# A change to a kernel

A Trainium2 kernel in raw Bass. Each change is traced through the code before it is run; then its result is given, and at the end why.

## The inputs

The reference program's inputs, by name, type and shape:

~~~text
L0_attn_x: float32 [2, 2048, 256]
L0_attn_WQ: float32 [256, 256]
L0_attn_bQ: float32 [256]
L0_attn_WK: float32 [256, 256]
L0_attn_bK: float32 [256]
L0_attn_WV: float32 [256, 256]
L0_attn_bV: float32 [256]
L0_attn_WO: float32 [256, 256]
L0_attn_bO: float32 [256]
L0_attn_rel_pos_table: float32 [1023, 16]
L0_ffn_Wr: float32 [48, 256]
L0_ffn_W1: float32 [48, 4, 256, 256]
L0_ffn_b1: float32 [48, 4, 256]
L0_ffn_W2: float32 [48, 4, 256, 64]
L0_ffn_b2: float32 [48, 4, 64]
~~~

## The kernel

This version passes the check below. Parts that the changes do not touch are left out, as marked.

~~~python
import concourse.bass as bass
from concourse import mybir
from contextlib import ExitStack
F32 = mybir.dt.float32
BF16 = mybir.dt.bfloat16
F16 = mybir.dt.float16
U32 = mybir.dt.uint32
ALU = mybir.AluOpType
ACT = mybir.ActivationFunctionType
AX = mybir.AxisListType
P = 128
B, T, D = 2, 2048, 256
H, DK = 16, 16
NT = B * T
TILES = NT // P
DT = D // P
MAXLEN = 512
E, S, M = 48, 4, 256
KO = D // S
CAP = int(1.5 * NT / E)
EPS = 1e-5
HG = 4
GROUPS = B * H // HG
QB = 512
# ... lines 25 to 28 left out
C = len(SPLIT_Q)
ROWS = C * DK
MROWS = 3
BAND = 5 * P
MASKED = -60000.0
NEG = -1.0e30
# ... lines 35 to 40 stand in the diff
def wait(eng, sem, count):
    if isinstance(count, int) and count <= 0:
        return
    eng.wait_ge(sem, count)
def hold(eng, sem, count, passed):
    if isinstance(count, int) and count <= 0:
        return
    eng.wait_ge(sem, count)
    if not isinstance(count, int):
        eng.sem_inc(passed, 1)
def moe_layer(nc, x, WQ, bQ, WK, bK, WV, bV, WO, bO, table, Wr, W1, b1, W2, b2, out):
    ctx = ExitStack()
    with ctx:
        def sb_in(stack):
            return lambda name, shape, dt: stack.enter_context(nc.sbuf_tensor(name, shape, dt))
        def sem(name):
            return ctx.enter_context(nc.semaphore(name))
        def dram(name, shape, dt):
            return nc.dram_tensor(name, shape, dt, kind="Internal").ap()
        sb = sb_in(ctx)
        q_dram = dram("q_split", [B * H, DK, C, T], BF16)
        k_dram = dram("k_split", [B * H, DK, C, T], BF16)
        v_dram = dram("v_groups", [GROUPS, P, KT * HG * 32], F32)
        m_dram = dram("row_max", [GROUPS * NQB, MROWS * HG * 4, P], BF16)
        bias_dram = dram("bias_parts", [H, 2, 768], F16)
# ... lines 66 to 98 stand in the diff
        x_loaded = [s["x_loaded0"], s["x_loaded1"]]
        split_stored = [s["split_stored0"], s["split_stored1"]]
        v_stored = [s["v_stored0"], s["v_stored1"]]
# ... lines 102 to 105 left out
        att_stored = [s["att_stored0"], s["att_stored1"]]
        at_loaded = [s["at_loaded0"], s["at_loaded1"]]
        xr_loaded = [s["xr_loaded0"], s["xr_loaded1"]]
# ... lines 109 to 120 stand in the diff
            bqk = sp_("bqk", [P, 4], F32)
            bV_b = sp_("bV_b", [P, D], F32)
            tabT = sp_("tabT", [H, MAXLEN], F32)
            far = sp_("far", [H, 1], F32)
# ... lines 125 to 132 left out
            v_st = sp_("v_st", [P, 2, 4, 4, HG, 32], F32)
        with ExitStack() as st:
            sa = sb_in(st)
            Qs = sa("Qs", [P, 2, HG, T], BF16)
            Ks = sa("Ks", [P, 2, HG, T], BF16)
# ... lines 138 to 145 left out
            m_parts = sa("m_parts", [P, MROWS, HG * 4], BF16)
            m_rows = sa("m_rows", [MROWS * HG * 4, P], BF16)
            o_sb = sa("o_sb", [P, QB], F32)
            recip = sa("recip", [P, 16], F32)
# ... lines 150 to 165 stand in the diff
        top_f = sc("top_f", [P, P], F32)
        up_v = sc("up_v", [E, 2, P], F32)
        rev = sc("rev", [E, 2, P], F32)
        tr = sc("tr", [P, 4, E], F32)
# ... lines 170 to 177 left out
        idx_c = sc("idx_c", [P, NBUF, 1], U32)
        xg = sc("xg", [P, NBUF, D], F32)
        xgT = sc("xgT", [P, 2, DT, P], F32)
        hid = sc("hid", [P, 2, 2 * S, P], F32)
# ... lines 182 to 192 stand in the diff
                         W1[bass.ds(e, 1)].rearrange("e s (t p) m -> p (e s t) m", p=P)).then_inc(w_loaded[n], 16)
# ... lines 194 to 200 stand in the diff
                sp.dma_start(w_nat[:, n, :, :], w.rearrange("(t p) i -> p t i", p=P)).then_inc(loaded_w, 16)
            sp.dma_start(wr_nat[:, :], Wr).then_inc(loaded_w, 16)
            sp.dma_start(tab_nat[:, :, :],
# ... lines 204 to 209 stand in the diff
            for dst, b in ((bV_b, bV), (bO_b, bO)):
                sp.dma_start(dst[:, :], b.rearrange("(a n) -> a n", a=1).to_broadcast([P, D])).then_inc(loaded_w, 16)
            def load_x(n, u):
                sp.dma_start(x_sb[:, u], x.rearrange("b t d -> (b t) d")[bass.ds(n * QB, QB), :].rearrange(
# ... lines 214 to 216 left out
            sp.wait_ge(s["bias_step"], 9)
            sp.dma_start(bias_dram[:, :, :], wide_h[:, :, :]).then_inc(s["bias_stored"], 16)
            sp.dma_start(biasr_dram[:, :], wide_r[:, :]).then_inc(s["bias_stored"], 16)
            sp.wait_ge(s["bias_stored"], 32)
            for part in range(2):
                sp.dma_start(biask_dram[:, part], bass.AP(
                    bias_dram.tensor, part * 768 + P, [[2 * 768, H], [-1, P], [1, BAND]])
# ... lines 224 to 229 stand in the diff
                    t0 = (2 * i + u) * QB
                    for j in range(4):
                        sp.wait_ge(s["s3_done"], 4 * n + j + 1)
                        dst = (q_dram, k_dram)[j // 2]
                        dst = dst[b * H + 8 * (j % 2):b * H + 8 * (j % 2) + 8, :, :, bass.ds(t0, QB)].rearrange(
                            "h d c t -> (h d) c t")
                        src = parts[:, j % 2]
# ... lines 237 to 254 left out
            store_pair(1, 1, False)
            for u in range(2):
# ... lines 257 to 262 stand in the diff
                                 src[bass.ds(p * H + hg * HG, HG), :, :, c * QB:(c + 1) * QB].rearrange(
                                     "h d c t -> (d c) h t")).then_inc(qk_loaded[p][c], 16)
            def load_bias_q(hg, p):
                sp.dma_start(bq_sb[:, p, :, :], biasq_dram[bass.ds(hg * HG, HG)].rearrange("h p c -> p h c")
# ... lines 267 to 273 left out
            def max_rows(g, p, qb):
# ... lines 275 to 279 left out
                sp.dma_start(Qs[ROWS:ROWS + MROWS, p, :, qb * QB:(qb + 1) * QB],
                             m_dram[bass.ds(unit, 1)].rearrange("u (s h i) t -> (u s) h (i t)", s=MROWS, h=HG)
                             ).then_inc(mrow_loaded[qb], 16)
# ... lines 283 to 290 stand in the diff
            def phase(g, hg, p):
                static = isinstance(g, int)
                has_before, has_next, has_two_on = not (static and g == 0), not (static and g == GROUPS - 1), \
# ... lines 294 to 307 left out
                if has_two_on:
                    sp.wait_ge(s["negmax_done"], NQB * g + NQB)
                    load_bias_q(hg + 1, p)
# ... lines 311 to 317 stand in the diff
                    if c == 0:
                        load_bias_q(0, p)
# ... lines 320 to 328 left out
            phase(6, 3, 0)
            phase(7, 3, 1)
# ... lines 331 to 355 stand in the diff
            with sp.Fori(0, E // NBUF - 1) as i:
# ... lines 357 to 392 stand in the diff
                        for j in range(4):
                            t = 4 * (2 * i + u + 4 * b) + j
                            pool.wait_ge(s["s2_done"], t + 1)
                            nc.gpsimd.tensor_tensor(parts[:, j % 2, 2], rest[:, j % 2], parts[:, j % 2, 1],
                                                    ALU.subtract).then_inc(s["s3_done"], 1)
            def split_max(unit):
                step = 4 * unit
                wait(pool, s["m_turned"], unit)
# ... lines 401 to 407 left out
                pool.wait_ge(s["msplit"], step + 3)
# ... lines 409 to 411 left out
            for u in range(2):
# ... lines 413 to 430 stand in the diff
            pool.wait_ge(s["wexp"], 2)
            nc.gpsimd.partition_all_reduce(allred[:, 1], pexp[:, :], P, bass.bass_isa.ReduceOp.add).then_inc(s["allmax"], 1)
            def gather(e, n):
                nc.gpsimd.tensor_copy(idx_c[:, n, :], idx[:, bass.ds(e, 1)]).then_inc(s["idx_copied"], 1)
                hold(pool, s["idx_copied"], e + 1, s["pool_passed"])
                nc.gpsimd.indirect_dma_start(
                    out=xg[:, n], out_offset=None, in_=x1_dram,
                    in_offset=bass.IndirectOffsetOnAxis(ap=idx_c[:, n, :], axis=0)).then_inc(gathered[n], 16)
            def scatter(e, n):
                hold(pool, s["y2_scaled"], e + 1, s["pool_passed"])
                nc.gpsimd.indirect_dma_start(
                    out=acc_dram, out_offset=bass.IndirectOffsetOnAxis(ap=idx_c[:, n, :], axis=0),
                    in_=y_sb[:, n % 2], in_offset=None, compute_op=ALU.add).then_inc(s["scattered"], 16)
# ... lines 444 to 452 stand in the diff
                    gather(NBUF * i + NBUF + n, n)
# ... lines 454 to 456 left out
        def _(act):
            for slot in range(2):
                act.sem_inc(split_stored[slot], 48)
# ... lines 460 to 473 left out
            def exps(g, qb):
                for kt in range(4 * (qb + 1)):
                    step = GROUP_STEPS * g + SCORE_STEPS[qb] + kt
# ... lines 477 to 490 left out
            group(7)
# ... lines 492 to 520 stand in the diff
                for j in range(2 * S):
# ... lines 522 to 526 left out
                                         ACT.Gelu, bias=b1_c[:, n, j:j + 1]).then_inc(s["gelu_done"], 1)
# ... lines 528 to 540 stand in the diff
                V.tensor_copy(dst[:, :, :].rearrange("p t o -> p (t o)"), ps[:, n, :]).then_inc(turned_copied, 1)
            dve.wait_ge(turned, 5)
            V.tensor_copy(WrT[:, :, :].rearrange("p t e -> p (t e)"), ps[:, 4, 0:DT * E]).then_inc(turned_copied, 1)
            dve.wait_ge(turned, 6)
            V.tensor_copy(b1T[:, :].rearrange("p (n j) -> p j n", j=2),
                          ps[:, 5, 0:E * S * 2].rearrange("p (j n) -> p j n", j=2)).then_inc(turned_copied, 1)
            dve.wait_ge(turned, 7)
            V.tensor_copy(tabT[:, :], ps[0:H, 6, :]).then_inc(s["bias_step"], 1)
            V.memset(wide[:, :], 0.0).then_inc(s["bias_step"], 1)
            dve.wait_ge(s["bias_step"], 2)
            V.tensor_scalar(wide[:, P:P + MAXLEN], tabT[:, :], tabT[:, MAXLEN - 1:MAXLEN], None, ALU.subtract
                            ).then_inc(s["bias_step"], 1)
            dve.wait_ge(s["bias_step"], 3)
            V.tensor_copy(wide_h[:, 0, :], wide[:, 0:768]).then_inc(s["bias_step"], 1)
            dve.wait_ge(s["bias_step"], 4)
            V.tensor_tensor(wide_h[:, 1, :], wide[:, 0:768], wide_h[:, 0, :], ALU.subtract).then_inc(s["bias_step"], 1)
            dve.wait_ge(s["bias_step"], 5)
            V.memset(wide[:, 0:P], NEG).then_inc(s["bias_step"], 1)
            V.memset(wide_h[:, 0, 0:P], MASKED).then_inc(s["bias_step"], 1)
# ... lines 560 to 567 stand in the diff
                dve.sem_inc(v_stored[u], 16)
            for b in range(B):
                with dve.Fori(0, 2) as i:
                    for u in range(2):
# ... lines 572 to 585 left out
                        for tt in range(4):
                            if tt % 2 == 0:
                                dve.wait_ge(s["v_ready"], 2 * n + tt // 2 + 1)
                            if tt == 0:
                                dve.wait_ge(v_stored[u], 16 + 16 * (i + 2 * b))
                            V.tensor_tensor(v_st[:, u, :, tt, :, 0:DK],
                                            ps[:, 6 + tt // 2, (tt % 2) * D:(tt % 2 + 1) * D].rearrange(
# ... lines 593 to 598 stand in the diff
                lo = max(0, i - 4 * c - 3)
                width = (i - 4 * c - lo + 1) * P
                for h in range(HG):
# ... lines 602 to 606 left out
                    dst = mpart[:, qb % 2, h, i_, c:c + 1]
# ... lines 608 to 670 left out
            with dve.Fori(0, 3) as i:
                schedule(du, (1 + 2 * i, 1))
                schedule(du, (2 + 2 * i, 0))
# ... lines 674 to 711 stand in the diff
                tv, ti = top_v[0:64 + E, 8 * r:8 * r + 8], top_i[0:64 + E, 8 * r:8 * r + 8]
# ... lines 713 to 781 left out
            for n in range(NBUF):
                e = E - NBUF + n
                if e + 1 < E:
# ... lines 785 to 802 stand in the diff
            pe.wait_ge(zeroed, 2)
            pe.wait_ge(consts, 3)
            pe.wait_ge(loaded_w, 16 * 10)
            for n in range(4):
                for it in range(DT):
                    for ot in range(DT):
                        last = tp(ps[:, n, it * D + ot * P:it * D + (ot + 1) * P],
                                  w_nat[:, n, ot, it * P:(it + 1) * P], ident[:, :])
                last.then_inc(turned, 1)
            for it in range(DT):
                last = tp(ps[:, 4, it * E:(it + 1) * E], wr_nat[:, it * P:(it + 1) * P], ident[0:E, 0:E])
            last.then_inc(turned, 1)
            pe.wait_ge(s["loaded_b1"], 16)
            for j in range(2):
                for r in range(2):
                    last = tp(ps[:, 5, (2 * j + r) * 96:(2 * j + r + 1) * 96], b1_nat[:, r, j::2], ident[0:96, 0:96])
            last.then_inc(turned, 1)
            for r in range(4):
                last = tp(ps[0:H, 6, r * P:(r + 1) * P], tab_nat[:, r, :], ident[:, :])
# ... lines 822 to 824 left out
            for b in range(B):
                with pe.Fori(0, 2) as i:
                    for u in range(2):
                        n = 2 * i + u + 4 * b
                        pe.wait_ge(x_loaded[u], 16 * (i + 2 * b) + 16)
                        for it in range(DT):
                            for a in range(4):
                                last = tp(ps[:, it, a * P:(a + 1) * P], x_sb[:, u, a, it * P:(it + 1) * P], ident[:, :])
                            last.then_inc(s["xT_ready"], 1)
                        pe.wait_ge(s["xT_copied"], 2 * n + 2)
                        for j in range(4):
                            pe.wait_ge(s["q32_done"], QFREE + 4 * (n - 1) + j + 1)
                            for it in range(DT):
                                last = mm(ps[:, 2 + j, :], lhsT=WT[:, j // 2, it, (j % 2) * P:(j % 2 + 1) * P],
# ... lines 839 to 942 left out
            def attended(i):
# ... lines 944 to 964 stand in the diff
                    pe.wait_ge(s["x1_copied"], 2 * i + u + 1)
# ... lines 966 to 986 stand in the diff
            pe.wait_ge(s["top_sel"], 1)
            def turn_tokens(e, n):
# ... lines 989 to 991 left out
                for it in range(DT):
                    last = tp(ps[:, 0, it * P:(it + 1) * P], xg[:, n, it * P:(it + 1) * P], ident[:, :])
                last.then_inc(s["xg_turned"], 1)
            def hidden(e, n):
                pe.wait_ge(w_loaded[n], 12 * (e - n) + 48)
                pe.wait_ge(s["xg_copied"], e + 1)
                for sl in range(S):
                    for j in range(2):
                        m = 2 * sl + j
                        for it in range(DT):
                            last = mm(ps[:, 2 + 2 * (n % 2) + m // 4, (m % 4) * P:(m % 4 + 1) * P],
                                      lhsT=w1_sb[:, n, sl, it, :].rearrange("p (c j) -> p c j", j=2)[:, :, j],
                                      rhs=xgT[:, n % 2, it, :], start=it == 0, stop=it == DT - 1)
                    if sl % 2 == 1:
                        last.then_inc(s["h_ready"], 1)
            def outputs(e, n):
# ... lines 1008 to 1014 stand in the diff
                        last = mm(bank[:, sl * KO:(sl + 1) * KO], lhsT=hid[:, n % 2, 2 * sl + j, :],
                                  rhs=w2_sb[:, n, sl, j * KO:(j + 1) * KO], start=False,
                                  stop=j == 1, skip_group_check=True)
                last.then_inc(s["y2_ready"], 1)
            turn_tokens(0, 0)
# ... lines 1020 to 1038 stand in the diff
def kernel(**inputs):
    import numpy as np
# ... lines 1041 to 1052 left out
~~~

## The check

Each version is built for the chip and then run in the instruction-level simulator with its race detector on. The run must end, and the outputs must be finite and agree with the reference within bounds. A version can fail by a data race, a semaphore race, a deadlock, NaN or inf, wrong values, a read of memory that it has not written, or a refusal by the build. The simulator fills memory that was never written with NaN and refuses most reads of bytes that still belong to an earlier tile.

## Change 1, to the kernel above

~~~diff
--- before.py
+++ after.py
@@ -35,6 +35,10 @@
 WLEN = 1152
 HALF = NT // 2
 NBUF = 4
+PAIR = 2 * P
+PAIRS = T // PAIR
+FBUF, FT = 4, 4
+CHUNKS = TILES // FT
 QFREE, VFREE = 4, 4
 SCORE_STEPS = [0, 4, 12, 24]
 GROUP_STEPS = 40
@@ -66,33 +70,34 @@
         biasr_dram = dram("bias_reversed", [H, WLEN], F32)
         biask_dram = dram("bias_by_key", [H, 2, P, BAND], F16)
         biasq_dram = dram("bias_by_query", [H, P, 1024], F32)
-        att_dram = dram("attended", [GROUPS, T, HG * DK], F32)
+        att_dram = dram("attended", [B, T, D], F32)
+        b2_dram = dram("b2_split", [E, 3, D], BF16)
         x1_dram = dram("normed", [NT, D], F32)
         acc_dram = dram("summed", [NT, D], F32)
         ps = ctx.enter_context(nc.psum_tensor("banks", [P, 8, 512], F32))
         ident = sb("ident", [P, P], F32)
         identb = sb("identb", [P, P], BF16)
         identh = sb("identh", [P, P], F16)
-        ones_row = sb("ones_row", [1, P], F32)
+        ones_rows = sb("ones_rows", [3, P], BF16)
         WOT = sb("WOT", [P, DT, D], F32)
         WrT = sb("WrT", [P, DT, E], F32)
         bO_b = sb("bO_b", [P, D], F32)
         b1T = sb("b1T", [P, E * S * 2], F32)
         w1_sb = sb("w1_sb", [P, NBUF, S, DT, M], F32)
         w2_sb = sb("w2_sb", [P, NBUF, S, 2 * KO], F32)
-        b2_sb = sb("b2_sb", [1, NBUF, D], F32)
-        names = """loaded_w loaded_b1 zeroed consts turned turned_copied ln_aggr fin_aggr dve_passed pool_passed pe_passed bias_step bias_stored
+        b2_sb = sb("b2_sb", [3, NBUF, D], BF16)
+        names = """v_cleared loaded_w loaded_b1 loaded_b2 b2_step b2_stored zeroed consts turned turned_copied ln_aggr fin_aggr dve_passed pool_passed pe_passed bias_step bias_stored
             x_loaded0 x_loaded1 xT_ready xT_copied qk_ready q32_done s1_done rest_done s2_done s3_done split_stored0
             split_stored1 v_ready v_copied v_stored0 v_stored1 pads
             biasq_loaded0 biasq_loaded1 group_loaded0 group_loaded1 mrow_stored
             s_ready exp_done max_ready max_done negmax_done msplit m_turned m_copied
             pv_done o_copied o_turned recip_done att_done att_stored0 att_stored1
-            at_loaded0 at_loaded1 xr_loaded0 xr_loaded1 at_turned at_copied y_ready ln_step std_done x1_done
-            x1_stored0 x1_stored1 x1_turned x1_copied lg_ready lg_copied xb_done
+            at_loaded0 at_loaded1 xr_loaded0 xr_loaded1 at_turned at_copied y_ready std_done x1_done
+            x1_stored0 x1_stored1 acc_copied res_done ln_stats ln_rstd var_done x1_turned x1_copied lg_ready lg_copied xb_done
             top_step top_moved top_conv top_turned top_sel allmax wexp
             w_loaded0 w_loaded1 w_loaded2 w_loaded3 idx_copied gathered0 gathered1 gathered2 gathered3 small_copied
             xg_turned xg_copied h_ready gelu_done y2_ready y2_scaled scattered
-            acc_loaded0 acc_loaded1 fin_step fin_std fin_done fin_stored0 fin_stored1""".split()
+            acc_loaded0 acc_loaded1 acc_loaded2 acc_loaded3 fin_bn fin_var fin_rstd fin_std fin_done fin_stored""".split()
         s = {n: sem(n) for n in names}
         loaded_w, zeroed, consts = s["loaded_w"], s["zeroed"], s["consts"]
         turned, turned_copied = s["turned"], s["turned_copied"]
@@ -109,12 +114,14 @@
         x1_stored = [s["x1_stored0"], s["x1_stored1"]]
         w_loaded = [s[f"w_loaded{n}"] for n in range(NBUF)]
         gathered = [s[f"gathered{n}"] for n in range(NBUF)]
-        acc_loaded = [s["acc_loaded0"], s["acc_loaded1"]]
-        fin_stored = [s["fin_stored0"], s["fin_stored1"]]
+        acc_loaded = [s[f"acc_loaded{n}"] for n in range(FBUF)]
         with ExitStack() as st:
             sp_ = sb_in(st)
             w_nat = sp_("w_nat", [P, 4, DT, D], F32)
             wr_nat = sp_("wr_nat", [E, D], F32)
+            b2_nat = sp_("b2_nat", [E, D], F32)
+            b2_rest = sp_("b2_rest", [E, D], F32)
+            b2_parts = sp_("b2_parts", [E, 3, D], BF16)
             b1_nat = sp_("b1_nat", [96, 2, M], F32)
             tab_nat = sp_("tab_nat", [P, 4, H], F32)
             WT = sp_("WT", [P, 3, DT, D], F32)
@@ -150,16 +157,18 @@
             att = sa("att", [P, 2, 4, HG * DK], F32)
         st = ctx.enter_context(ExitStack())
         sc = sb_in(st)
-        at_in = sc("at_in", [P, 2, 4, HG * DK], F32)
-        xr = sc("xr", [P, 2, D], F32)
-        xb = sc("xb", [P, 2, D], F32)
-        atT = sc("atT", [P, 2, DT, P], F32)
-        res = sc("res", [P, 2, D], F32)
-        x1 = sc("x1", [P, 2, D], F32)
-        x1T = sc("x1T", [P, 2, DT, P], F32)
-        stats = sc("stats", [P, 2, 6], F32)
-        mv = sc("mv", [P, 2, 2], F32)
-        std = sc("std", [P, 2, 2], F32)
+        at_in = sc("at_in", [P, 2, 2, D], F32)
+        xr = sc("xr", [P, 2, 2, D], F32)
+        xb = sc("xb", [P, 2, 2, D], F32)
+        atT = sc("atT", [P, 2, DT, PAIR], F32)
+        res = sc("res", [P, 2, 2, D], F32)
+        x1 = sc("x1", [P, 2, 2, D], F32)
+        x1T = sc("x1T", [P, 2, DT, PAIR], F32)
+        stats = sc("stats", [P, 4, 6], F32)
+        mv = sc("mv", [P, 4, 2], F32)
+        var = sc("var", [P, 4], F32)
+        std = sc("std", [P, 4], F32)
+        rstd = sc("rstd", [P, 4], F32)
         logits = sc("logits", [P, HALF], F32)
         top_v = sc("top_v", [P, P], F32)
         top_i = sc("top_i", [P, P], U32)
@@ -182,11 +191,13 @@
         b1_c = sc("b1_c", [P, NBUF, 2 * S], F32)
         gate_c = sc("gate_c", [P, NBUF, 1], F32)
         y_sb = sc("y_sb", [P, 2, D], F32)
-        fin_in = sc("fin_in", [P, 2, D], F32)
-        fin_out = sc("fin_out", [P, 2, D], F32)
-        fstats = sc("fstats", [P, 2, 6], F32)
-        fmv = sc("fmv", [P, 2, 2], F32)
-        fstd = sc("fstd", [P, 2, 2], F32)
+        fin_in = sc("fin_in", [P, FBUF, FT, D], F32)
+        fin_out = sc("fin_out", [P, FBUF, FT, D], F32)
+        fstats = sc("fstats", [P, 2, FT, 6], F32)
+        fmv = sc("fmv", [P, 2, FT, 2], F32)
+        fvar = sc("fvar", [P, 2, FT], F32)
+        fstd = sc("fstd", [P, 2, FT], F32)
+        frstd = sc("frstd", [P, 2, FT], F32)
         block = ctx.enter_context(nc.Block())
         def expert_load(sp, e, n):
             sp.dma_start(w1_sb[:, n, :, :, :].rearrange("p s t m -> p (s t) m"),
@@ -194,7 +205,7 @@
             sp.dma_start(w2_sb[:, n, :, :],
                          W2[bass.ds(e, 1)].rearrange("e s (p j) k -> p (e s) (j k)", p=P)).then_inc(w_loaded[n], 16)
             sp.dma_start(b2_sb[:, n, :],
-                         b2[bass.ds(e, 1)].rearrange("e s k -> e (s k)")).then_inc(w_loaded[n], 16)
+                         b2_dram[bass.ds(e, 1)].rearrange("e r k -> (e r) k")).then_inc(w_loaded[n], 16)
         @block.sync
         def _(sp):
             for n, w in enumerate((WQ, WK, WV, WO)):
@@ -204,6 +215,7 @@
                          table[MAXLEN - 1:2 * MAXLEN - 1, :].rearrange("(r p) h -> p r h", p=P)).then_inc(loaded_w, 16)
             sp.dma_start(b1_nat[:, :, :], b1.rearrange("e s m -> (e s) m").rearrange("(r p) m -> p r m", p=96)
                          ).then_inc(s["loaded_b1"], 16)
+            sp.dma_start(b2_nat[:, :], b2.rearrange("e s k -> e (s k)")).then_inc(s["loaded_b2"], 16)
             with nc.allow_non_contiguous_dma(reason="two small bias vectors, one element to a partition"):
                 for n, b in enumerate((bQ, bK)):
                     sp.dma_start(bqk[:, 2 * n:2 * n + 2], b.rearrange("(t p) -> p t", p=P)).then_inc(loaded_w, 16)
@@ -224,6 +236,8 @@
                     ).then_inc(s["bias_stored"], 16)
             sp.dma_start(biasq_dram[:, :, :], bass.AP(
                 biasr_dram.tensor, P - 1, [[WLEN, H], [-1, P], [1, 1024]])).then_inc(s["bias_stored"], 16)
+            sp.wait_ge(s["b2_step"], 4)
+            sp.dma_start(b2_dram[:, :, :], b2_parts[:, :, :]).then_inc(s["b2_stored"], 16)
             def store_pair(i, b, load_more):
                 for u in range(2):
                     n = 2 * i + u + 4 * b
@@ -257,6 +271,7 @@
                 sp.wait_ge(split_stored[u], 48 + 48 * 2 * 8)
                 sp.wait_ge(v_stored[u], 16 + 16 * 4)
             sp.wait_ge(s["bias_stored"], 80)
+            sp.wait_ge(s["b2_stored"], 16)
             def load_chunk(hg, p, c):
                 for dst, src in ((Qs, q_dram), (Ks, k_dram)):
                     sp.dma_start(dst[0:ROWS, p, :, c * QB:(c + 1) * QB],
@@ -283,8 +298,8 @@
             def store_att(g, hg, p, qb):
                 sp.wait_ge(s["att_done"], NQB * g + qb + 1)
                 sp.dma_start(
-                    att_dram[bass.ds(p * 4 + hg, 1), qb * QB:(qb + 1) * QB, :].rearrange(
-                        "g (i p) n -> p (g i) n", p=P), att[:, qb % 2]).then_inc(att_stored[qb % 2], 16)
+                    att_dram[p, qb * QB:(qb + 1) * QB, bass.ds(hg * HG * DK, HG * DK)].rearrange(
+                        "(i p) n -> p i n", p=P), att[:, qb % 2]).then_inc(att_stored[qb % 2], 16)
             def first_maxima():
                 for qb in range(NQB - 1):
                     max_rows(0, 0, qb)
@@ -311,7 +326,7 @@
                     for c in range(4):
                         sp.wait_ge(s["s_ready"], 2 * (GROUP_STEPS * g + SCORE_STEPS[3] + 4 * c + 4))
                         load_chunk(hg + 1, p, c)
-            sp.wait_ge(s["pads"], 1)
+            sp.wait_ge(s["pads"], 2)
             for p in range(2):
                 for c in range(4):
                     load_chunk(0, p, c)
@@ -331,25 +346,28 @@
             store_att(7, 3, 1, 3)
             for u in range(2):
                 sp.wait_ge(att_stored[u], 16 * 16)
-            def load_token_tile(i, u):
-                sp.dma_start(at_in[:, u], att_dram[u * 4:u * 4 + 4, bass.ds(i * P, P), :].rearrange(
-                    "g p n -> p g n")).then_inc(at_loaded[u], 16)
-                sp.dma_start(xr[:, u], x[u, bass.ds(i * P, P), :]).then_inc(xr_loaded[u], 16)
-            for u in range(2):
-                load_token_tile(0, u)
+            def load_tokens(i, u):
+                for dst, src, sm in ((at_in, att_dram, at_loaded[u]), (xr, x, xr_loaded[u])):
+                    sp.dma_start(dst[:, u], src[u, bass.ds(i * PAIR, PAIR), :].rearrange("(v p) n -> p v n", p=P)
+                                 ).then_inc(sm, 16)
             def store_x1(i, u):
                 sp.wait_ge(s["x1_done"], 2 * i + u + 1)
-                for dst in (x1_dram, acc_dram):
-                    sp.dma_start(dst[bass.ds(i * P + u * T, P), :], x1[:, u]).then_inc(x1_stored[u], 16)
-            with sp.Fori(0, 15) as i:
+                sp.dma_start(x1_dram[bass.ds(i * PAIR + u * T, PAIR), :].rearrange("(v p) n -> p v n", p=P),
+                             x1[:, u]).then_inc(x1_stored[u], 16)
+            for u in range(2):
+                load_tokens(0, u)
+            with sp.Fori(0, PAIRS - 1) as i:
                 for u in range(2):
                     sp.wait_ge(s["at_turned"], 2 * i + u + 1)
                     sp.wait_ge(s["xb_done"], 2 * i + u + 1)
-                    load_token_tile(i + 1, u)
+                    load_tokens(i + 1, u)
                 for u in range(2):
                     store_x1(i, u)
             for u in range(2):
-                store_x1(15, u)
+                store_x1(PAIRS - 1, u)
+            for u in range(2):
+                sp.wait_ge(x1_stored[u], 16 * PAIRS)
+            sp.dma_start(acc_dram[:, :], x1_dram[:, :]).then_inc(s["acc_copied"], 16)
             sp.wait_ge(s["top_conv"], 1)
             sp.dma_start(up_v[:, 0, :], top_v[64:64 + E, :]).then_inc(s["top_moved"], 16)
             sp.dma_start(up_v[:, 1, :], top_f[64:64 + E, :]).then_inc(s["top_moved"], 16)
@@ -357,36 +375,30 @@
                 for n in range(NBUF):
                     sp.wait_ge(s["y2_ready"], NBUF * i + n + 1)
                     expert_load(sp, NBUF * i + NBUF + n, n)
-            def load_sum(i, u):
-                sp.dma_start(fin_in[:, u], acc_dram[bass.ds((2 * i + u) * P, P), :]).then_inc(acc_loaded[u], 16)
+            def sum_rows(flat, c):
+                return flat[bass.ds(c * FT * P, FT * P), :].rearrange("(v p) n -> p v n", p=P)
             out_flat = out.rearrange("b t d -> (b t) d")
             sp.wait_ge(s["scattered"], 16 * E)
-            for u in range(2):
-                load_sum(0, u)
-            with sp.Fori(0, 15) as i:
-                for u in range(2):
-                    sp.wait_ge(s["fin_done"], 2 * i + u + 1)
-                    sp.dma_start(out_flat[bass.ds((2 * i + u) * P, P), :], fin_out[:, u]).then_inc(fin_stored[u], 16)
-                    load_sum(i + 1, u)
-            for u in range(2):
-                sp.wait_ge(s["fin_done"], 30 + u + 1)
-                sp.dma_start(out_flat[(30 + u) * P:(31 + u) * P, :], fin_out[:, u]).then_inc(fin_stored[u], 16)
-            for u in range(2):
-                sp.wait_ge(fin_stored[u], 16 * 16)
+            for n in range(FBUF):
+                sp.dma_start(fin_in[:, n], sum_rows(acc_dram, n)).then_inc(acc_loaded[n], 16)
+            for n in range(FBUF):
+                sp.wait_ge(s["fin_done"], n + 1)
+                sp.dma_start(sum_rows(out_flat, n), fin_out[:, n]).then_inc(s["fin_stored"], 16)
+                sp.dma_start(fin_in[:, n], sum_rows(acc_dram, FBUF + n)).then_inc(acc_loaded[n], 16)
+            for n in range(FBUF):
+                sp.wait_ge(s["fin_done"], FBUF + n + 1)
+                sp.dma_start(sum_rows(out_flat, FBUF + n), fin_out[:, n]).then_inc(s["fin_stored"], 16)
+            sp.wait_ge(s["fin_stored"], 16 * CHUNKS)
         @block.gpsimd
         def _(pool):
             nc.gpsimd.memset(ident[:, :], 0.0).then_inc(zeroed, 1)
-            nc.gpsimd.memset(ones_row[:, :], 1.0).then_inc(consts, 1)
+            nc.gpsimd.memset(ones_rows[:, :], 1.0).then_inc(consts, 1)
             pool.wait_ge(zeroed, 1)
             nc.gpsimd.affine_select(out=ident[:, :], in_=ident[:, :], compare_op=ALU.not_equal, fill=1.0,
                                     base=0, pattern=[[-1, P]], channel_multiplier=1).then_inc(zeroed, 1)
             pool.wait_ge(zeroed, 2)
             nc.gpsimd.tensor_copy(identb[:, :], ident[:, :]).then_inc(consts, 1)
             nc.gpsimd.tensor_copy(identh[:, :], ident[:, :]).then_inc(consts, 1)
-            nc.gpsimd.memset(v_st[:, :].rearrange("p u g t h e -> p (u g t h e)"), 0.0).then_inc(zeroed, 1)
-            pool.wait_ge(zeroed, 3)
-            nc.gpsimd.memset(v_st[:, :].rearrange("p u g t h e -> p (u g t h) e")[:, :, DK:DK + 1], 1.0
-                             ).then_inc(consts, 1)
             for b in range(B):
                 with pool.Fori(0, 2) as i:
                     for u in range(2):
@@ -413,18 +425,20 @@
                 pool.wait_ge(split_stored[u], 48 + 48 * 2 * 8)
                 pool.wait_ge(v_stored[u], 16 + 16 * 4)
             pool.wait_ge(s["bias_stored"], 80)
-            nc.gpsimd.memset(Ks[ROWS:P, :, :, :].rearrange("p a h t -> p (a h t)"), 1.0).then_inc(s["pads"], 1)
+            pool.wait_ge(s["b2_stored"], 16)
+            nc.gpsimd.memset(Ks[ROWS:P, 1, :, :].rearrange("p h t -> p (h t)"), 1.0).then_inc(s["pads"], 1)
             for unit in range(NQB):
                 split_max(unit)
             with pool.Fori(NQB, NQB * GROUPS) as unit:
                 split_max(unit)
             def add_output_bias(i):
                 for u in range(2):
-                    wait(pool, s["ln_step"], 8 * (i - 1) + 4 * u + 1)
+                    wait(pool, s["res_done"], 2 * (i - 1) + u + 1)
                     pool.wait_ge(xr_loaded[u], 16 * i + 16)
-                    nc.gpsimd.tensor_tensor(xb[:, u], xr[:, u], bO_b[:, :], ALU.add).then_inc(s["xb_done"], 1)
+                    nc.gpsimd.tensor_tensor(xb[:, u], xr[:, u], bO_b[:, :].rearrange("p (a n) -> p a n", a=1
+                                            ).to_broadcast([P, 2, D]), ALU.add).then_inc(s["xb_done"], 1)
             add_output_bias(0)
-            with pool.Fori(1, 16) as i:
+            with pool.Fori(1, PAIRS) as i:
                 add_output_bias(i)
             pool.wait_ge(s["top_sel"], 2)
             nc.gpsimd.partition_all_reduce(allred[:, 0], pick_v[:, :], P, bass.bass_isa.ReduceOp.max).then_inc(s["allmax"], 1)
@@ -444,9 +458,10 @@
                 hold(pool, s["scattered"], 16 * e + 16, s["pool_passed"])
             pool.wait_ge(s["top_sel"], 4)
             for u in range(2):
-                pool.wait_ge(x1_stored[u], 32 * 16)
+                pool.wait_ge(x1_stored[u], 16 * PAIRS)
             for n in range(NBUF):
                 gather(n, n)
+            pool.wait_ge(s["acc_copied"], 16)
             with pool.Fori(0, E // NBUF - 1) as i:
                 for n in range(NBUF):
                     scatter(NBUF * i + n, n)
@@ -492,29 +507,28 @@
             def turn_attended(i):
                 for u in range(2):
                     act.wait_ge(s["at_turned"], 2 * i + u + 1)
-                    nc.scalar.copy(atT[:, u], ps[:, u, 0:2 * P]).then_inc(s["at_copied"], 1)
+                    nc.scalar.copy(atT[:, u], ps[:, u, :]).then_inc(s["at_copied"], 1)
             def turn_x1(i):
                 for u in range(2):
                     act.wait_ge(s["x1_turned"], 2 * i + u + 1)
-                    nc.scalar.copy(x1T[:, u], ps[:, 4 + u, 0:2 * P]).then_inc(s["x1_copied"], 1)
+                    nc.scalar.copy(x1T[:, u], ps[:, 4 + u, :]).then_inc(s["x1_copied"], 1)
             def root(i):
-                for u in range(2):
-                    act.wait_ge(s["ln_step"], 8 * i + 4 * u + 3)
-                    nc.scalar.activation(std[:, u, 0:1], std[:, u, 1:2], ACT.Sqrt).then_inc(s["std_done"], 1)
+                act.wait_ge(s["var_done"], i + 1)
+                nc.scalar.activation(std[:, :], var[:, :], ACT.Sqrt).then_inc(s["std_done"], 1)
             def keep_logits(i):
                 for u in range(2):
                     act.wait_ge(s["lg_ready"], 2 * i + u + 1)
-                    nc.scalar.copy(logits[64 * u:64 * u + E, bass.ds(i * P, P)],
-                                   ps[64 * u:64 * u + E, 6 + u, 0:P]).then_inc(s["lg_copied"], 1)
+                    nc.scalar.copy(logits[64 * u:64 * u + E, bass.ds(i * PAIR, PAIR)],
+                                   ps[64 * u:64 * u + E, 6 + u, 0:PAIR]).then_inc(s["lg_copied"], 1)
             turn_attended(0)
             root(0)
-            with act.Fori(1, 16) as i:
+            with act.Fori(1, PAIRS) as i:
                 turn_attended(i)
                 turn_x1(i - 1)
                 root(i)
                 keep_logits(i - 1)
-            turn_x1(15)
-            keep_logits(15)
+            turn_x1(PAIRS - 1)
+            keep_logits(PAIRS - 1)
             act.wait_ge(s["wexp"], 1)
             nc.scalar.activation(pexp[:, :], pick_d[:, :], ACT.Exp).then_inc(s["wexp"], 1)
             def gelus(e, n):
@@ -528,13 +542,16 @@
             with act.Fori(0, E // NBUF) as i:
                 for n in range(NBUF):
                     gelus(NBUF * i + n, n)
-            with act.Fori(0, 16) as i:
-                for u in range(2):
-                    act.wait_ge(s["fin_step"], 8 * i + 4 * u + 3)
-                    nc.scalar.activation(fstd[:, u, 0:1], fstd[:, u, 1:2], ACT.Sqrt).then_inc(s["fin_std"], 1)
+            for c in range(CHUNKS):
+                act.wait_ge(s["fin_var"], c + 1)
+                nc.scalar.activation(fstd[:, c % 2], fvar[:, c % 2], ACT.Sqrt).then_inc(s["fin_std"], 1)
         @block.vector
         def _(dve):
             V = nc.vector
+            V.memset(v_st[:, :].rearrange("p u g t h e -> p (u g t h e)"), 0.0).then_inc(s["v_cleared"], 1)
+            dve.wait_ge(s["v_cleared"], 1)
+            V.memset(v_st[:, :].rearrange("p u g t h e -> p (u g t h) e")[:, :, DK:DK + 1], 1.0
+                     ).then_inc(s["v_cleared"], 1)
             for n in range(4):
                 dve.wait_ge(turned, n + 1)
                 dst = WT[:, n] if n < 3 else WOT
@@ -560,8 +577,17 @@
             V.memset(wide_h[:, 1, 0:P], 0.0).then_inc(s["bias_step"], 1)
             dve.wait_ge(s["bias_step"], 8)
             V.tensor_copy(wide_r[:, :], wide[:, ::-1]).then_inc(s["bias_step"], 1)
+            dve.wait_ge(s["loaded_b2"], 16)
+            V.tensor_copy(b2_parts[:, 0, :], b2_nat[:, :]).then_inc(s["b2_step"], 1)
+            dve.wait_ge(s["b2_step"], 1)
+            V.tensor_tensor(b2_rest[:, :], b2_nat[:, :], b2_parts[:, 0, :], ALU.subtract).then_inc(s["b2_step"], 1)
+            dve.wait_ge(s["b2_step"], 2)
+            V.tensor_copy(b2_parts[:, 1, :], b2_rest[:, :]).then_inc(s["b2_step"], 1)
+            dve.wait_ge(s["b2_step"], 3)
+            V.tensor_tensor(b2_parts[:, 2, :], b2_rest[:, :], b2_parts[:, 1, :], ALU.subtract
+                            ).then_inc(s["b2_step"], 1)
             dve.wait_ge(loaded_w, 16 * 10)
-            dve.wait_ge(consts, 4)
+            dve.wait_ge(s["v_cleared"], 2)
             dve.sem_inc(s["q32_done"], QFREE)
             dve.sem_inc(s["v_copied"], VFREE)
             for u in range(2):
@@ -593,6 +619,12 @@
                                                 "p (g h d) -> p g h d", g=4, h=HG),
                                             bV_b[:, :].rearrange("p (g h d) -> p g h d", g=4, h=HG),
                                             ALU.add).then_inc(s["v_copied"], 1)
+            for u in range(2):
+                dve.wait_ge(split_stored[u], 48 + 48 * 2 * 8)
+                dve.wait_ge(v_stored[u], 16 + 16 * 4)
+            dve.wait_ge(s["bias_stored"], 80)
+            dve.wait_ge(s["b2_stored"], 16)
+            V.memset(Ks[ROWS:P, 0, :, :].rearrange("p h t -> p (h t)"), 1.0).then_inc(s["pads"], 1)
             def maxima(g, p, qb, kt):
                 i_, c = divmod(kt, qb + 1)
                 i = 4 * qb + i_
@@ -674,38 +706,38 @@
             schedule(du, (7, 1))
             take_output(7, 3)
             normalise(7, 3)
-            def layer_norm(i, u, y, xin, r, stt, mvt, sdt, step, stdsem, aggr, waits):
-                for sm, v in waits:
-                    dve.wait_ge(sm, v)
-                base = 8 * i + 4 * u
-                if y is not None:
-                    V.tensor_tensor(r, y, xin, ALU.add).then_inc(step, 1)
-                    dve.wait_ge(step, base + 1)
-                    V.bn_stats(stt, r).then_inc(step, 1)
-                else:
-                    V.bn_stats(stt, r).then_inc(step, 2)
-                hold(dve, step, base + 2, s["dve_passed"])
-                V.bn_aggr(mvt, stt).then_inc(aggr, 1)
-                dve.wait_ge(aggr, 2 * i + u + 1)
-                V.tensor_scalar(sdt[:, 1:2], mvt[:, 1:2], EPS, None, ALU.add).then_inc(step, 1)
-                dve.wait_ge(stdsem, 2 * i + u + 1)
-                V.reciprocal(sdt[:, 1:2], sdt[:, 0:1]).then_inc(step, 1)
-                dve.wait_ge(step, base + 4)
             V.memset(logits[:, :], 0.0).then_inc(s["lg_copied"], 1)
             def norm1(i):
-                for u in range(2):
-                    layer_norm(i, u, ps[:, 2 + u, 0:D], xb[:, u], res[:, u], stats[:, u], mv[:, u], std[:, u],
-                               s["ln_step"], s["std_done"], s["ln_aggr"],
-                               ((s["y_ready"], 2 * i + u + 1), (s["xb_done"], 2 * i + u + 1)))
+                wait(dve, s["x1_done"], 2 * i)
+                for u in range(2):
+                    dve.wait_ge(s["y_ready"], 2 * i + u + 1)
+                    dve.wait_ge(s["xb_done"], 2 * i + u + 1)
+                    V.tensor_tensor(res[:, u], ps[:, 2 + u, :].rearrange("p (v n) -> p v n", v=2), xb[:, u], ALU.add
+                                    ).then_inc(s["res_done"], 1)
+                for u in range(2):
+                    dve.wait_ge(s["res_done"], 2 * i + u + 1)
+                    for v in range(2):
+                        V.bn_stats(stats[:, 2 * u + v], res[:, u, v]).then_inc(s["ln_stats"], 1)
+                hold(dve, s["ln_stats"], 4 * i + 4, s["dve_passed"])
+                for uv in range(4):
+                    V.bn_aggr(mv[:, uv], stats[:, uv]).then_inc(s["ln_aggr"], 1)
+                dve.wait_ge(s["ln_aggr"], 4 * i + 4)
+                V.tensor_scalar(var[:, :], mv[:, :, 1], EPS, None, ALU.add).then_inc(s["var_done"], 1)
+                dve.wait_ge(s["std_done"], i + 1)
+                V.reciprocal(rstd[:, :], std[:, :]).then_inc(s["ln_rstd"], 1)
+                dve.wait_ge(s["ln_rstd"], i + 1)
+                for u in range(2):
                     if not (isinstance(i, int) and i == 0):
-                        dve.wait_ge(x1_stored[u], 32 * i)
+                        dve.wait_ge(x1_stored[u], 16 * i)
                         dve.wait_ge(s["x1_turned"], 2 * i + u - 1)
-                    V.tensor_scalar(x1[:, u], res[:, u], mv[:, u, 0:1], std[:, u, 1:2], ALU.subtract, ALU.mult
-                                    ).then_inc(s["x1_done"], 1)
+                    for v in range(2):
+                        last = V.tensor_scalar(x1[:, u, v], res[:, u, v], mv[:, 2 * u + v, 0:1],
+                                               rstd[:, 2 * u + v:2 * u + v + 1], ALU.subtract, ALU.mult)
+                    last.then_inc(s["x1_done"], 1)
             norm1(0)
-            with dve.Fori(1, 16) as i:
+            with dve.Fori(1, PAIRS) as i:
                 norm1(i)
-            dve.wait_ge(s["lg_copied"], 33)
+            dve.wait_ge(s["lg_copied"], 2 * PAIRS + 1)
             lg = logits[0:64 + E, :]
             cnt = 0
             for r in range(CAP // 8):
@@ -785,18 +817,30 @@
                     small(e + 1, (n + 1) % NBUF)
                     turn_tokens(e + 1, (n + 1) % NBUF)
                 scale_y(e, n)
-            def norm2(i):
-                for u in range(2):
-                    layer_norm(i, u, None, None, fin_in[:, u], fstats[:, u], fmv[:, u], fstd[:, u],
-                               s["fin_step"], s["fin_std"], s["fin_aggr"],
-                               ((acc_loaded[u], 16 * i + 16),))
-                    if not (isinstance(i, int) and i == 0):
-                        dve.wait_ge(fin_stored[u], 16 * i)
-                    V.tensor_scalar(fin_out[:, u], fin_in[:, u], fmv[:, u, 0:1], fstd[:, u, 1:2],
-                                    ALU.subtract, ALU.mult).then_inc(s["fin_done"], 1)
-            norm2(0)
-            with dve.Fori(1, 16) as i:
-                norm2(i)
+            def fin_stats(c):
+                wait(dve, s["fin_done"], c - 1)
+                dve.wait_ge(acc_loaded[c % FBUF], 16 * (c // FBUF) + 16)
+                for v in range(FT):
+                    V.bn_stats(fstats[:, c % 2, v], fin_in[:, c % FBUF, v]).then_inc(s["fin_bn"], 1)
+                for v in range(FT):
+                    dve.wait_ge(s["fin_bn"], FT * c + v + 1)
+                    V.bn_aggr(fmv[:, c % 2, v], fstats[:, c % 2, v]).then_inc(s["fin_aggr"], 1)
+                dve.wait_ge(s["fin_aggr"], FT * c + FT)
+                V.tensor_scalar(fvar[:, c % 2], fmv[:, c % 2, :, 1], EPS, None, ALU.add).then_inc(s["fin_var"], 1)
+            def fin_norm(c):
+                dve.wait_ge(s["fin_std"], c + 1)
+                V.reciprocal(frstd[:, c % 2], fstd[:, c % 2]).then_inc(s["fin_rstd"], 1)
+                dve.wait_ge(s["fin_rstd"], c + 1)
+                wait(dve, s["fin_stored"], 16 * (c - FBUF + 1))
+                for v in range(FT):
+                    last = V.tensor_scalar(fin_out[:, c % FBUF, v], fin_in[:, c % FBUF, v], fmv[:, c % 2, v, 0:1],
+                                           frstd[:, c % 2, v:v + 1], ALU.subtract, ALU.mult)
+                last.then_inc(s["fin_done"], 1)
+            fin_stats(0)
+            for c in range(CHUNKS):
+                if c + 1 < CHUNKS:
+                    fin_stats(c + 1)
+                fin_norm(c)
         @block.tensor
         def _(pe):
             mm, tp = nc.tensor.matmul, nc.tensor.transpose
@@ -944,21 +988,26 @@
                 for u in range(2):
                     pe.wait_ge(at_loaded[u], 16 * i + 16)
                     for it in range(DT):
-                        last = tp(ps[:, u, it * P:(it + 1) * P],
-                                  at_in[:, u].rearrange("p g n -> p (g n)")[:, it * P:(it + 1) * P], ident[:, :])
+                        for v in range(2):
+                            last = tp(ps[:, u, it * PAIR + v * P:it * PAIR + (v + 1) * P],
+                                      at_in[:, u, v, it * P:(it + 1) * P], ident[:, :])
                     last.then_inc(s["at_turned"], 1)
             def project_out(i):
                 for u in range(2):
                     pe.wait_ge(s["at_copied"], 2 * i + u + 1)
-                    for it in range(DT):
-                        last = mm(ps[:, 2 + u, 0:D], lhsT=atT[:, u, it, :], rhs=WOT[:, it, :],
-                                  start=it == 0, stop=it == DT - 1)
+                    wait(pe, s["res_done"], 2 * (i - 1) + u + 1)
+                    for v in range(2):
+                        for it in range(DT):
+                            last = mm(ps[:, 2 + u, v * D:(v + 1) * D], lhsT=atT[:, u, it, v * P:(v + 1) * P],
+                                      rhs=WOT[:, it, :], start=it == 0, stop=it == DT - 1)
                     last.then_inc(s["y_ready"], 1)
             def turn_x1(i):
                 for u in range(2):
                     pe.wait_ge(s["x1_done"], 2 * i + u + 1)
                     for it in range(DT):
-                        last = tp(ps[:, 4 + u, it * P:(it + 1) * P], x1[:, u, it * P:(it + 1) * P], ident[:, :])
+                        for v in range(2):
+                            last = tp(ps[:, 4 + u, it * PAIR + v * P:it * PAIR + (v + 1) * P],
+                                      x1[:, u, v, it * P:(it + 1) * P], ident[:, :])
                     last.then_inc(s["x1_turned"], 1)
             def route(i):
                 for u in range(2):
@@ -966,21 +1015,21 @@
                     if not (isinstance(i, int) and i == 0):
                         pe.wait_ge(s["lg_copied"], 2 * i + u)
                     for it in range(DT):
-                        last = mm(ps[64 * u:64 * u + E, 6 + u, 0:P], lhsT=WrT[:, it, :], rhs=x1T[:, u, it, :],
+                        last = mm(ps[64 * u:64 * u + E, 6 + u, 0:PAIR], lhsT=WrT[:, it, :], rhs=x1T[:, u, it, :],
                                   start=it == 0, stop=it == DT - 1)
                     last.then_inc(s["lg_ready"], 1)
             pe.wait_ge(s["att_done"], 32)
             attended(0)
             project_out(0)
-            with pe.Fori(1, 16) as i:
+            with pe.Fori(1, PAIRS) as i:
                 attended(i)
+                project_out(i)
                 turn_x1(i - 1)
-                project_out(i)
                 route(i - 1)
-            turn_x1(15)
-            route(15)
+            turn_x1(PAIRS - 1)
+            route(PAIRS - 1)
             pe.wait_ge(s["top_conv"], 2)
-            pe.wait_ge(s["lg_copied"], 33)
+            pe.wait_ge(s["lg_copied"], 2 * PAIRS + 1)
             for n, src in enumerate((top_v[0:E, :], top_f[0:E, :], rev[:, 0, :], rev[:, 1, :])):
                 last = tp(ps[:, 0, n * E:(n + 1) * E], src, ident[0:E, 0:E])
             last.then_inc(s["top_turned"], 1)
@@ -1008,7 +1057,7 @@
                 bank = ps[:, 6 + n % 2, 0:D]
                 if not (isinstance(e, int) and e < 2):
                     pe.wait_ge(s["y2_scaled"], e - 1)
-                mm(bank, lhsT=ones_row[:, :], rhs=b2_sb[:, n, :], start=True, stop=True)
+                mm(bank, lhsT=ones_rows[:, :], rhs=b2_sb[:, n, :], start=True, stop=True)
                 for sl in range(S):
                     for j in range(2):
                         pe.wait_ge(s["gelu_done"], 8 * e + 2 * sl + j + 1)
@@ -1020,19 +1069,21 @@
             for n in range(NBUF):
                 hidden(n, n)
                 turn_tokens(n + 1, (n + 1) % NBUF)
-                outputs(n, n)
+                if n > 0:
+                    outputs(n - 1, n - 1)
             with pe.Fori(1, E // NBUF - 1) as i:
                 for n in range(NBUF):
                     e = NBUF * i + n
                     hidden(e, n)
                     turn_tokens(e + 1, (n + 1) % NBUF)
-                    outputs(e, n)
+                    outputs(e - 1, (n - 1) % NBUF)
             for n in range(NBUF):
                 e = E - NBUF + n
                 hidden(e, n)
                 if e + 1 < E:
                     turn_tokens(e + 1, (n + 1) % NBUF)
-                outputs(e, n)
+                outputs(e - 1, (n - 1) % NBUF)
+            outputs(E - 1, NBUF - 1)
 _INS = ["L0_attn_x", "L0_attn_WQ", "L0_attn_bQ", "L0_attn_WK", "L0_attn_bK", "L0_attn_WV", "L0_attn_bV",
         "L0_attn_WO", "L0_attn_bO", "L0_attn_rel_pos_table", "L0_ffn_Wr", "L0_ffn_W1", "L0_ffn_b1",
         "L0_ffn_W2", "L0_ffn_b2"]
~~~

### Trace

1. The diff, hunk by hunk.
 - Constants: PAIR 256, PAIRS 8, FBUF 4, FT 4, CHUNKS 8.
 - `att_dram` becomes [B,T,D]. `b2_dram`, `ones_rows` and `b2_sb` hold three bf16 parts. The semaphore list changes, and `fin_stored0/1` becomes one `fin_stored`.
 - `b2_nat/b2_rest/b2_parts` are added. The `sc` tensors at_in through x1T double, and fin_in/fin_out hold four slots of four tiles.
 - `expert_load` reads `b2_dram`. SP loads b2 and stores its parts. The `pads` wait becomes 2, and `store_att`, `load_tokens` and `store_x1` are reshaped.
 - One DRAM copy fills `acc_dram`. The final loads and stores are unrolled.
 - The v_st clear moves to DVE, and the Ks pad is split between Pool and DVE. Pool's bias add is doubled.
 - ACT and DVE take pairs in norm 1 and chunks in norm 2.
 - PE transposes and projects pairs, and `outputs` runs one expert late.

2. v_st. DVE clears it, waits `v_cleared` 1, writes the ones column, and waits `v_cleared` 2 before its first copy into v_st. Stores follow `v_copied`. Pool now gives `zeroed` 2 and `consts` 3, which are exactly PE's printed waits. Closed.

3. b2. SP's load raises `loaded_b2` to 16. DVE makes parts 0, rest, 1 and 2 with waits 1, 2 and 3 between them. SP waits `b2_step` 4, stores, and waits `b2_stored` 16 before `load_chunk`. The first `expert_load` calls are in omitted lines, so their position is not visible. The matmul has K=3, bf16 by bf16, into fp32 PSUM with start=True, and later products accumulate. `loaded_w` still counts ten DMAs.

4. Ks pad. Does DVE's memset hit live bytes of the earlier stack? DVE waits both `split_stored`, both `v_stored`, `bias_stored` 80 (32+32+16) and `b2_stored` 16. These are the waits Pool carries. The halves Ks[.., 0] and Ks[.., 1] are disjoint, and SP waits `pads` 2. Closed.

5. Attention output. `store_att` writes batch p, columns hg*64 to hg*64+63. `load_tokens` reads batch u, rows i*256 to i*256+255, and column order stays (group, n). SP waits all `att_stored` first. The last trip, i=7, ends at row 2047.

6. Does the `logits` memset, which follows `normalise(7, 3)` without a wait on `att_stored`, now reach `att`? The seven tensors before it are 4096 B each, 28672 B, plus small ones. Logits therefore spans about 29 to 37 KiB, which falls in Qs and Ks (32768 B each). Att lies beyond 65536 B. By then PE has finished all scores. Closed. Permanent space shrinks (b2_sb 4096 to 2048 B).

7. Norm 1, PE side. `attended(i)` rewrites bank u after `project_out(i-1)` waited `at_copied`. `project_out(i)` rewrites bank 2+u after `res_done` 2(i-1)+u+1. At i=1 these are 1 and 2, and at i=7 they are 13 and 14. The v=1 start in the same bank clears bits, not data, after v=0 has finished (the Trainium skill, PSUM page). Bank 4+u is guarded by the `x1_copied` wait in `route(i-1)`. Bank 6+u is guarded by `lg_copied` 2i+u, which counts the memset's 1.

8. Can the new PE order deadlock? `project_out(i)` needs `at_copied` of i and the residual of i-1. The x1 write of norm1(i) needs `x1_turned` 2i+u-1, given by `turn_x1(i-1)` right after `project_out(i)`. ACT's `root(i)` needs `var_done` i+1, which does not depend on x1 of i. SP's store of i-1 needs only at_turned, xb_done and x1_done of i-1. No cycle. `lg_copied` ends at 17, as waited.

9. Norm 1 on DVE. `wait(dve, s["x1_done"], 2 * i)` protects res, mv and rstd. Stats are overwritten after `ln_aggr` 4i. `x1_stored` 16*i matches one store per trip. At most one store per slot is outstanding, because the next x1 write waits for it.

10. Accumulator copy. SP waits `x1_stored` 128 on both slots, then copies. Pool waits `acc_copied` 16 before any scatter. Closed.

11. Delayed outputs. Before `hidden(e)`, `outputs(e-2)` has waited the last gelu of e-2, so banks 2+2(n%2) and the next are free. At i=1, n=0, `outputs(3, 3)` waits `y2_scaled` 2. The next gather needed by `turn_tokens(e+1)` depends on scatter e-3, already produced. DVE's copy e+1 depends on scale e-1, whose outputs precede `hidden(e+1)`. The final `outputs(47, 3)` completes the count.

12. Norm 2 inputs. `acc_loaded[n]` is one semaphore per slot. The second load of slot n waits `fin_done` n+1, and chunk 4's stats wait 32. fmv, fvar, fstd and frstd alternate and are covered by `fin_done` c-1. No cycle: fin_norm(0) precedes stats 4.

13. Norm 2 outputs. Does `wait(dve, s["fin_stored"], 16 * (c - FBUF + 1))` identify the right store? For c=0..3 the value is at most 0, so there is no wait. SP issues store 0 at `fin_done` 1, store 1 at 2, store 2 at 3 and store 3 at 4, all with `.then_inc(s["fin_stored"], 16)`, and no wait on `fin_stored` separates them.

14. At c=4 DVE waits for 16 and rewrites fin_out[:, 0], meaning store 0 is done. fin_norm(3) ran before, so stores 0 to 3 may all be in flight. The +1 increments of stores 1, 2 and 3 can supply part of the 16. The Trainium skill's DMA page says two DMAs in flight sharing one semaphore let such a wait pass early, and completion is not FIFO per issuing engine.

15. Does another line order it? `acc_loaded[0]` at 32 comes from a load issued after store 0 on SP, but issue does not order completion. `fin_done` shows only that DVE wrote. c=5 waits 32 and c=7 waits 64, with stores up to 6 possibly issued, in the same state. Only SP's closing wait for 128 covers every increment. The old code had `fin_stored[u]` per slot, each with one store outstanding. The finding stands: different increments can meet the wait, and the write to fin_out[:, 0] is then not ordered with store 0's read.

16. Weighing. The earlier stages close on the printed lines. The shared `fin_stored` is a fault in semaphore use first and a data race on fin_out only as its consequence. The values may well come out right in simulation, so the detector is what would report it. The expected outcome is a semaphore race at the chunk-4 wait. The remaining doubt is whether the detector takes DMAs from one queue as completing in order.

Verdict before the run: it fails with a semaphore race (chance of passing: 21 in 100).

### Result

The version passed the check.

## Why change 1 passed

A near version failed with a data race:

~~~text
RaceCondition: Single-core race (core 0)
WRITE(res) without proper synchronization with prior op READ(res) which is DVE instruction #2468, but this WRITE is only synchronized with DVE instructions through #2467.
Prior Instruction I-6290 : DVE TensorScalarPtr wait:S[ln_rstd]>=1 out=[dt.float32@x1_set:[[1024, 128], [1, 256]]] in=[dt.float32@res_set:[[1024, 128], [1, 256]], dt.float32@mv_set:[[8, 128], [1, 1]], dt.float32@rstd_set:[[4, 128], [1, 1]]] op0=AluOpType.subtract reverse0=False op1=AluOpType.mult reverse1=False apply_transpose=False is_tensor_scalar_addr=False is_scalar_tensor_tensor=False is_tensor_tensor_scan=False negate_second_output=False 
[cut]
~~~

From that version to this one:

~~~diff
--- before.py
+++ after.py
@@ -709,4 +709,5 @@
             V.memset(logits[:, :], 0.0).then_inc(s["lg_copied"], 1)
             def norm1(i):
+                wait(dve, s["x1_done"], 2 * i)
                 for u in range(2):
                     dve.wait_ge(s["y_ready"], 2 * i + u + 1)
@@ -818,4 +819,5 @@
                 scale_y(e, n)
             def fin_stats(c):
+                wait(dve, s["fin_done"], c - 1)
                 dve.wait_ge(acc_loaded[c % FBUF], 16 * (c // FBUF) + 16)
                 for v in range(FT):
~~~

The easiest place to break is the regrouped `norm1`. It ends a trip with four `tensor_scalar` reads of `res`, `mv` and `rstd`, and the next trip begins by writing `res[:, u]`.

In the near version nothing between them waited for those reads. The message gives the rule: the write to `res` was ordered with DVE only through #2467, while the read was #2468. The named reader waits `ln_rstd` >= 1 and writes x1, so it is likely the first one of `norm1(0)`, and #2467 likely the reciprocal. Queue order on one engine did not count.

`wait(dve, s["x1_done"], 2 * i)` closes it. At i=1 it needs 2, which the last read of each u supplies. At i=7 it needs 14. The old `layer_norm` alternated u, so the other slot's `step` waits followed each last read before its buffer was rewritten.

`wait(dve, s["fin_done"], c - 1)` stands likewise before each chunk: c=2 needs 1, so `fin_norm(0)` has read `fmv[:, 0]` and `frstd[:, 0]` before slot 0 is rewritten. Here the `fin_bn` waits before each `bn_aggr`, on instructions issued after `fin_norm(0)`, already cover those reads. The message stopped at `res`, so a report at this second place is not run.

The shared `fin_stored` waits were accepted by this check. Nothing printed says by which rule; it may credit these stores in issue order, or count the `acc_loaded` wait that comes before each rewrite.

The trace in hindsight. Step 15 made the forecast wrong: it set `acc_loaded[0]` at 32 aside with "issue does not order completion." The code and the DMA page support step 14's "The +1 increments of stores 1, 2 and 3 can supply part of the 16." only for the `fin_stored` wait taken alone. That the detector takes no order from that later load was assumed; step 16 named this doubt and still forecast C. Nothing printed settles the checker's rule before the run, so the shared count deserved less weight as a forecast of a report.

The shared count stays in the passing version. At c=4 DVE waits for 16 while stores 0 to 3 may be in flight, so that wait alone does not identify store 0. But `fin_stats(4)` has already waited for `acc_loaded[0]` at 32, from a load that SP issued after store 0. Both transfers have 128 partitions as their slowest dimension, so by the DMA page both should use all 16 engines, and on each engine a later descriptor's completion means that the earlier ones have finished reading. By that account store 0 has read `fin_out[:, 0]` before the rewrite. It is not run on a chip.

Steps 9 and 12 quoted or named the two added waits and got their values right. Step 9 passed over its wait quickly, without saying that the last reads of a trip would otherwise be unordered with the next write to `res`.

To carry over. When per-slot steps on one engine are regrouped so that a trip ends with reads, check that a wait covering the last read stands before the next trip's first write to each buffer. Where several DMAs in flight share a semaphore and a partial total is awaited, look for another wait that covers the same DMA, and keep the chip hazard separate from the forecast of what the simulator reports.
